# A change to a kernel

A Trainium2 kernel in raw Bass. Each change is traced through the code before it is run; then its result is given, and at the end why.

## The inputs

The reference program's inputs, by name, type and shape:

~~~text
L0_attn_x: float32 [2, 2048, 256]
L0_attn_W_q: float32 [256, 256]
L0_attn_W_k: float32 [256, 256]
L0_attn_W_v: float32 [256, 256]
L0_attn_W_o: float32 [256, 256]
L0_ffn_w_router: float32 [256, 16]
L0_ffn_w_fc: float32 [16, 256, 128]
L0_ffn_w_gate: float32 [16, 256, 128]
L0_ffn_w_proj: float32 [16, 128, 256]
L0_c: float32 [2, 256]
L0_wmod: float32 [256, 1536]
L1_attn_Wq: float32 [256, 256]
L1_attn_Wk: float32 [256, 256]
L1_attn_Wv: float32 [256, 256]
L1_attn_Wo: float32 [256, 256]
L1_ffn_W_qkv: float32 [256, 768]
L1_ffn_b_qkv: float32 [768]
L1_ffn_W_gate: float32 [256, 8]
L1_ffn_b_gate: float32 [8]
L1_ffn_W_experts: float32 [8, 256, 256]
L1_ffn_b_experts: float32 [8, 256]
L1_c: float32 [2, 256]
L1_wmod: float32 [256, 1536]
~~~

## The kernel

This version passes the check below. Parts that the changes do not touch are left out, as marked.

~~~python
from collections import namedtuple
from contextlib import ExitStack
import numpy as np
import concourse.bass as bass
from concourse import mybir
ALU = mybir.AluOpType
ACT = mybir.ActivationFunctionType
AX = mybir.AxisListType
F32 = mybir.dt.float32
BF16 = mybir.dt.bfloat16
F32R = mybir.dt.float32r
I32 = mybir.dt.int32
U32 = mybir.dt.uint32
ds = bass.ds
P = 128
B, T, D = 2, 2048, 256
NH, HD = 16, 16
NT = B * T // P
TPB = T // P
G = 512
TPG = G // P
GPB = T // G
KH = D // P
HG = 4
# ... lines 25 to 27 left out
NPART = 2
NSHIFT = 2
# ... lines 30 to 34 left out
E0, CAP = 16, 256
SLOTS = E0 * B * CAP
E1 = 8
HID = 128
# ... lines 39 to 43 left out
def allocators(ctx, nc, tag):
# ... lines 45 to 53 left out
    return (lambda name, shape, dt=F32: ctx.enter_context(nc.sbuf_tensor(f"{tag}_{name}", shape, dt)),
            lambda name, shape, dt=F32: ctx.enter_context(nc.psum_tensor(f"{tag}_{name}", shape, dt)),
# ... lines 56 to 58 left out
def group_of(b, q):
    return b * GPB + q
# ... lines 61 to 65 left out
        sb, pb, sem = allocators(ctx, nc, "mod")
# ... lines 67 to 73 left out
        cols = pb("mod_cols", [P, 512])
        rows = pb("mod_rows", [P, 2 * B, 512])
        consts_loaded, c_loaded, w_loaded = sem("consts_loaded"), sem("c_loaded"), sem("w_loaded")
        c_exp, c_step, silu_ready, rows_ready = sem("c_exp"), sem("c_step"), sem("silu_ready"), sem("rows_ready")
        cols_done, gates_done, mod_step = sem("cols_done"), sem("gates_done"), sem("mod_step")
        no_shift_set, no_shift_stored = sem("no_shift_set"), sem("no_shift_stored")
        block = ctx.enter_context(nc.Block())
# ... lines 81 to 92 left out
        def _(pool):
            nc.gpsimd.memset(no_shift[:], 0.0).then_inc(no_shift_set, 1)
            pool.wait_ge(no_shift_set, 1)
            pool.dma_start(io.q_lo.rearrange("b h r t -> (b h) r t")[:, 0:NSHIFT], no_shift[:]).then_inc(no_shift_stored, 16)
            pool.wait_ge(no_shift_stored, 16)
        @block.scalar
        def _(act):
            act.wait_ge(c_loaded, 16)
            nc.scalar.activation(sig[:], cT[:], ACT.Exp, scale=-1.0).then_inc(c_exp, 1)
# ... lines 102 to 159 left out
def ln_buffers(ctx, nc, tag, ring=1):
    sb, pb, sem = allocators(ctx, nc, tag)
    return named(
        stats=sb("ln_stats", [P, TPG, 6]), mv=sb("ln_mv", [P, TPG, 2]), std=sb("ln_std", [P, TPG]),
        rstd=sb("ln_rstd", [P, TPG]), z=sb("ln_z", [P, TPG, D]), hT=sb("ln_hT", [P, ring * KH, G]),
        zT=pb("ln_zT", [P, KH, G]),
        stats_done=sem("ln_stats_done"), var_ready=sem("ln_var_ready"), std_ready=sem("ln_std_ready"),
        rstd_ready=sem("ln_rstd_ready"), z_ready=sem("ln_z_ready"), zT_ready=sem("ln_zT_ready"),
        h_ready=sem("ln_h_ready"))
# ... lines 169 to 189 left out
        for half in range(KH):
# ... lines 191 to 195 left out
def ln_shift(nc, act, m, ln, n, b, layer, which, h_free=lambda: None, slot=0):
    act.wait_ge(ln.zT_ready, n + 1)
    h_free()
    for half in range(KH):
        shift = m.modv[:, layer, 2 * which, half, ds(b, 1)]
        scale = m.modv[:, layer, 2 * which + 1, half, ds(b, 1)]
        dst = ln.hT[:, ds(slot * KH + half, 1)].rearrange("p a n -> p (a n)")
        nc.scalar.activation(dst, ln.zT[:, half], ACT.Identity, bias=shift, scale=scale).then_inc(ln.h_ready, 1)
def split_buffers(ctx, nc, tag):
    sb, pb, sem = allocators(ctx, nc, tag)
    return named(
        whole=sb("sp_whole", [P, 4, G]), parts=sb("sp_parts", [P, 4, NPART, G], F32R),
        whole_ready=sem("sp_whole_ready"), hi_ready=sem("sp_hi_ready"),
        lo_ready=sem("sp_lo_ready"), stored=sem("sp_stored"))
def split_scalar_hi(nc, act, sp, n, a):
    act.wait_ge(sp.whole_ready, n * 4 + a + 1)
    act.wait_ge(sp.stored, n * (16 * 4 * NPART))
    nc.scalar.activation(sp.parts[:, a, 0], sp.whole[:, a], ACT.Copy).then_inc(sp.hi_ready, 1)
def split_vector_lo(nc, dve, sp, n, a):
    dve.wait_ge(sp.hi_ready, n * 4 + a + 1)
    nc.vector.tensor_tensor(sp.parts[:, a, 1], sp.whole[:, a], sp.parts[:, a, 0].bitcast(F32), ALU.subtract).then_inc(sp.lo_ready, 1)
# ... lines 217 to 220 left out
        for part, (dram, row0) in enumerate((((io.q_hi, 0), (io.q_lo, NSHIFT)), ((io.k_hi, 0), (io.k_lo, 0)))[a // 2]):
# ... lines 222 to 227 left out
def store_values(sync, io, va, v_copied, v_stored, n, b, q):
    sync.wait_ge(v_copied, n * 2 + 2)
    for g in range(NHG):
        dst = io.v_rows[ds(b, 1), g].rearrange("a p t n -> (a p) t n")[:, ds(q * TPG, TPG)]
        sync.dma_start(dst, va[:, :, g * VROW:(g + 1) * VROW]).then_inc(v_stored, 16)
QR = 4
NB = GPB * NHG
LEAD = 8
MAXI = HG * TPG * 2
FIRST = MAXI + 2 * LEAD
CUTS = 32
NQ, NK, NSH = 16 * 6, 16 * 6, 16 * 2 * NSHIFT
def attention_inputs(ctx, nc, tag):
    sb, _, sem = allocators(ctx, nc, tag)
# ... lines 242 to 245 left out
                 rows_set=sem("rows_set"), slot_ready=sem("slot_ready"), slot_taken=sem("slot_taken"),
# ... lines 247 to 249 left out
    for half in range(2):
# ... lines 251 to 263 left out
        pair, tile, part = maximum_parts(k % MAXI)
        for half in range(2):
# ... lines 266 to 278 left out
        for half in range(2):
# ... lines 280 to 294 left out
def store_shift(eng, io, ai, n, j):
    eng.wait_ge(ai.cols_ready, n + 1)
    eng.dma_start(io.shift, ai.max_cols[:]).then_inc(ai.cols_stored, 16)
    eng.wait_ge(ai.cols_stored, 16 * (n + 1))
    for part in range(NSHIFT):
        for half in range(2):
            row = half * HROWS + SHIFT0 + part
            dst = ai.q[:].bitcast(F32)[row:row + 1, j % QR].rearrange("r p (t b i) -> r (p t) b i", b=P // CUTS, i=CUTS)
            src = io.shift.rearrange("(b r h c) i -> r h c b i", r=NSHIFT, h=2, c=PAIRS * TPG)
            eng.dma_start(dst, src[part:part + 1, half]).then_inc(ai.shift_stored, 16)
def heads_of(dram):
    return dram.rearrange("b (i g p s) c t -> (b i) g s c p t", g=NHG, p=PAIRS, s=2)
def load_queries(eng, io, ai, it, j):
    q_raw, q_hi, q_lo = ai.q[:].bitcast(F32), heads_of(io.q_hi), heads_of(io.q_lo)
    for half in range(2):
        row = half * HROWS
        for row0, rows, dram in ((0, HD, q_hi), (HD, HD, q_hi), (SHIFT0, LOROWS, q_lo)):
            src = dram[ds(it, 1), j // GPB, half].rearrange("a c p t -> (a c) p t")
            eng.dma_start(q_raw[row + row0:row + row0 + rows, j % QR],
                          src[:, :, (j % GPB) * G:(j % GPB + 1) * G]).then_inc(ai.q_loaded[j % QR], 16)
def load_keys(eng, io, ai, k, it, g):
    k_hi, k_lo = heads_of(io.k_hi), heads_of(io.k_lo)
    for half in range(2):
        row = half * HROWS
        for row0, dram in ((0, k_hi), (HD, k_lo), (SHIFT0 + NSHIFT, k_hi)):
            src = dram[ds(it, 1), g, half].rearrange("a c p t -> (a c) p t")
            eng.dma_start(k[:].bitcast(F32)[row + row0:row + row0 + HD], src).then_inc(ai.k_loaded[g % 2], 16)
def store_and_load_ahead(sync, io, ai, va, v_copied, v_stored, sp, paired):
    for q in range(GPB):
        n = GPB + q
        store_values(sync, io, va, v_copied, v_stored, n, 1, q)
        split_store(sync, io, sp, n, 1, q, paired=paired)
        if q == 0:
            sync.wait_ge(sp.stored, GPB * 16 * 4 * NPART)
            load_keys(sync, io, ai, ai.k[0], 0, 0)
        else:
            load_queries(sync, io, ai, 0, q - 1)
    store_shift(sync, io, ai, 0, 0)
# ... lines 333 to 339 stand in the diff
        prod = sb("prod", [P, 4, G])
        va = sb("va", [P, TPG, NH * AUG])
        qk_ps = pb("qk_ps", [P, 4, G])
        v_ps = pb("v_ps", [P, TPG, D])
        loaded, ones_set = sem("loaded"), sem("ones_set")
        qk_ready, v_ready, v_copied, v_stored = sem("qk_ready"), sem("v_ready"), sem("v_copied"), sem("v_stored")
        prod_ready = sem("prod_ready")
        block = ctx.enter_context(nc.Block())
        @block.sync
        def _(sync):
            sync.dma_start(w_qk[:], io.l0_wqk).then_inc(loaded, 16)
# ... lines 351 to 367 stand in the diff
            ln_stats(nc, dve, m, ln, 0, 0)
# ... lines 369 to 406 stand in the diff
                        dst = va[:, 2 * pair:2 * pair + 2].rearrange("p t (h c) -> p t h c", c=AUG)[:, :, :, 0:HD]
# ... lines 408 to 414 stand in the diff
            pe.wait_ge(loaded, 64)
            with pe.Fori(0, B * GPB // 2) as i:
                for slot in range(2):
                    n = 2 * i + slot
                    h = ln.hT[:, slot * KH:(slot + 1) * KH]
                    pe.wait_ge(ln.h_ready, n * KH + KH)
# ... lines 421 to 436 left out
NG = NHG
# ... lines 438 to 441 left out
def softmax_attention(nc, m, io, ai, tag, zero_slots=False, last=False):
    with ExitStack() as ctx:
        sb, pb, sem = allocators(ctx, nc, tag)
# ... lines 445 to 458 left out
        slot_ready, slot_taken, rows_set, shift_stored = ai.slot_ready, ai.slot_taken, ai.rows_set, ai.shift_stored
        o_copied, inv_ready, o_ready = sem("o_copied"), sem("inv_ready"), sem("o_ready")
        o_stored, att_loaded = sem("o_stored"), sem("att_loaded")
        att_scaled, x_added, out_stored = sem("att_scaled"), sem("x_added"), sem("out_stored")
        zeros = sb("zeros", [P, ZEROS])
        zero_ready, slots_zeroed = sem("zero_ready"), sem("slots_zeroed")
        NIT = B * NHG // NG
# ... lines 466 to 469 left out
        block = ctx.enter_context(nc.Block())
# ... lines 471 to 476 left out
        att_rows = io.att_rows.rearrange("b (q k i) (g h c) -> b g h q i k c", q=GPB, i=32, g=NG, h=HG)
# ... lines 478 to 482 left out
        def load_result(eng, n, it, q):
            rows = io.att_rows[ds(it, 1), q * G:(q + 1) * G].rearrange("a (t p) d -> p (a t) d", p=P)
            dst = m.att[:, ds(it, 1), q * TPG:(q + 1) * TPG].rearrange("p a t d -> p (a t) d")
            eng.wait_ge(o_stored, (n + 1) * 16 * HG)
            eng.dma_start(dst, rows).then_inc(att_loaded, 16)
        @block.sync
        def _(sync):
            load_v(sync, 0, 0)
            with sync.Fori(0, NIT) as it:
                ahead = (it + 1) % NIT
                for j in range(NB):
# ... lines 494 to 496 left out
                    if j % GPB == 0:
                        g = j // GPB + 1
                        load_keys(sync, io, ai, k_sb[g % 2], it if g < NG else ahead, g % NG)
                        sync.wait_ge(pv_done, n * KT)
                        load_v(sync, it if g < NG else ahead, g % NG)
# ... lines 502 to 512 stand in the diff
                sync.wait_ge(k_loaded[g], NK * (NIT * NG // 2 + (g == 0)))
                sync.wait_ge(v_loaded[g], 16 * (NIT * NG // 2 + (g == 0)))
            sync.wait_ge(shift_stored, NSH * (NIT * NB + 1))
        @block.gpsimd
        def _(pool):
            set_shift_rows(nc, k_sb[1], ai)
            if zero_slots:
                pool.wait_ge(rows_set, 4)
                nc.gpsimd.memset(zeros[:], 0.0).then_inc(zero_ready, 1)
                pool.wait_ge(zero_ready, 1)
                pool.wait_ge(exp_done, KT * HG)
                flat = io.slot_rows.rearrange("(p n) d -> p (n d)", p=P)
                for k in range(SLOTS * D // P // ZEROS):
                    pool.dma_start(flat[:, k * ZEROS:(k + 1) * ZEROS], zeros[:]).then_inc(slots_zeroed, 16)
# ... lines 527 to 544 stand in the diff
            def maxima(used, r, j, k, it2):
                if k == 0:
                    pe.wait_ge(q_loaded[j % QR], NQ * (it2 * (NB // QR) + j // QR + 1))
                    if j % GPB == 0:
                        g = j // GPB
                        if g == 1:
                            pe.wait_ge(rows_set, 4)
                        pe.wait_ge(k_loaded[g % 2], NK * (it2 * (NG // 2) + g // 2 + 1))
                pe.wait_ge(slot_taken, used - 1)
                pair, tile, part = maximum_parts(k)
                for half in range(2):
                    rows = slice(half * HROWS, half * HROWS + XROWS)
# ... lines 557 to 675 left out
def wo_buffers(ctx, nc, tag, aT_ps=None, y_ps=None):
    sb, pb, sem = allocators(ctx, nc, tag)
    return named(
        a=sb("wo_a", [P, TPG, D]), aT=sb("wo_aT", [P, KH, G]), y=sb("wo_y", [P, TPG, D]), w=sb("wo_w", [P, KH, D]),
        aT_ps=pb("wo_aT_ps", [P, KH, G]) if aT_ps is None else aT_ps,
        y_ps=pb("wo_y_ps", [P, TPG, D]) if y_ps is None else y_ps,
# ... lines 682 to 687 left out
        for half in range(KH):
# ... lines 689 to 694 left out
        for kh in range(KH):
# ... lines 696 to 702 left out
    for half in range(KH):
# ... lines 704 to 707 left out
        gate = m.gates[:, layer, 0, ds(b, 1)].broadcast_to([P, 2, D])
# ... lines 709 to 711 left out
        xs = m.x[:, ds(n * TPG + 2 * pair, 2)]
# ... lines 713 to 716 left out
    sb, pb, sem = allocators(ctx, nc, tag)
# ... lines 718 to 725 left out
def route_vector(nc, dve, m, rt, n, logits_ps, bias=None):
# ... lines 727 to 759 left out
    steps_done()
    for k in range(2):
        step(nc.vector.tensor_tensor(rt.hot[:, k], wide(rt.idx_f[:, :, k]),
# ... lines 763 to 769 stand in the diff
        w, w_gated, w_router = sb("w", [P, KH, D]), sb("w_gated", [P, B, KH, D]), sb("w_router", [P, KH, E0])
        aT, hT = sb("aT", [P, KH, G]), sb("hT", [P, 2, KH, G])
        stats, mv = sb("stats", [P, 2, TPG, 6]), sb("mv", [P, N, TPG, 2])
        std, rstd = sb("std", [P, N, TPG]), sb("rstd", [P, N, TPG])
# ... lines 774 to 785 stand in the diff
        loaded, w_ready, ones_set = sem("loaded"), sem("w_ready"), sem("ones_set")
        a_turned, aT_copied, y_ready, x_added = sem("a_turned"), sem("aT_copied"), sem("y_ready"), sem("x_added")
# ... lines 788 to 799 stand in the diff
            for b in range(B):
                pool.wait_ge(put_ready, 2 * b + 2)
                for k in range(2):
                    for t in range(TPB):
# ... lines 804 to 819 stand in the diff
                pe.wait_ge(x_added, n * 2)
                for t in range(TPG):
                    for kh in range(KH):
# ... lines 823 to 839 left out
                last.then_inc(logits_ready, 1)
            def count(b):
                pe.wait_ge(chosen_ready, 2 * b + 2)
# ... lines 843 to 851 stand in the diff
            turn(0)
            for s in range(N):
# ... lines 854 to 868 stand in the diff
                act.wait_ge(a_turned, n + 1)
                act.wait_ge(y_ready, n * 2)
                for half in range(KH):
                    nc.scalar.activation(aT[:, half], aT_ps[:, half], ACT.Copy).then_inc(aT_copied, 1)
# ... lines 873 to 875 left out
            def shift(n):
                act.wait_ge(zT_ready, n + 1)
                if n >= 2:
                    act.wait_ge(logits_ready, n - 1)
                for half in range(KH):
                    nc.scalar.activation(hT[:, n % 2, half], zT_ps[:, half], ACT.Identity, bias=m.modv[:, 0, 2, half, n // GPB:n // GPB + 1],
                                         scale=m.modv[:, 0, 3, half, n // GPB:n // GPB + 1]).then_inc(h_ready, 1)
# ... lines 883 to 886 left out
            for s in range(N):
# ... lines 888 to 891 left out
                if s >= 1:
                    shift(s - 1)
# ... lines 894 to 899 stand in the diff
            def step_done(*instructions):
                for ins in instructions:
                    ins.then_inc(step, 1)
                    done[0] += 1
                dve.wait_ge(step, done[0])
            def add(n):
                for pair in range(2):
                    dve.wait_ge(y_ready, n * 2 + pair + 1)
                    xs = m.x[:, n * TPG + 2 * pair:n * TPG + 2 * pair + 2]
# ... lines 909 to 930 left out
            def choose(b):
# ... lines 932 to 941 left out
                for k in range(2):
                    nc.vector.tensor_tensor(m.chosen[:, b, k], wide(idx_f[:, :, k]), m.iota[:].unsqueeze(1).broadcast_to([P, TPB, E0]),
                                            ALU.is_equal).then_inc(chosen_ready, 1)
                dve.wait_ge(chosen_ready, 2 * b + 2)
# ... lines 946 to 963 stand in the diff
                step_done(nc.vector.tensor_tensor(over[:], over[:], base[:], ALU.add),
                          nc.vector.tensor_scalar(spot[:, 1], pos[:], float(CAP), None, ALU.min))
                step_done(nc.vector.tensor_tensor(spot[:, 0], over[:], pos[:], ALU.add),
                          nc.vector.tensor_tensor(spot[:, 1], spot[:, 1], base[:], ALU.add))
                nc.vector.tensor_copy(put_at[:, b].rearrange("p k t -> p (k t)"), spot[:, 0]).then_inc(put_ready, 1)
                nc.vector.tensor_copy(m.get_at[:, b].rearrange("p k t -> p (k t)"), spot[:, 1]).then_inc(put_ready, 1)
                dve.wait_ge(put_ready, 2 * b + 2)
            dve.wait_ge(loaded, 32)
            for b in range(B):
                for kh in range(KH):
# ... lines 974 to 1094 stand in the diff
        ln = ln_buffers(ctx, nc, "lin")
        HV = NHH * AUG
        HW = P // HG
# ... lines 1098 to 1109 left out
        va = sb("va", [P, 2, NH * AUG])
# ... lines 1111 to 1117 left out
        loaded, ones_set = sem("loaded"), sem("ones_set")
        qk_ready, qk_copied = sem("qk_ready"), sem("qk_copied")
        one_ready, state_read = sem("one_ready"), sem("state_read")
        kv_ready, k_copied, v_copied = sem("kv_ready"), sem("k_copied"), sem("v_copied")
# ... lines 1122 to 1124 left out
        block = ctx.enter_context(nc.Block())
        TB1 = TPB + 1
        @block.sync
        def _(sync):
            sync.dma_start(w_qk[:], io.l1_wqk).then_inc(loaded, 16)
            sync.dma_start(w_v[:], io.l1_wv).then_inc(loaded, 16)
            sync.dma_start(head_of[:], io.head_of).then_inc(loaded, 16)
            sync.dma_start(parity[:], io.parity).then_inc(loaded, 16)
            sync.dma_start(wo.w[:], io.l1_wo).then_inc(loaded, 16)
# ... lines 1134 to 1357 left out
def project_layer1_ffn(nc, m, io, ai):
    with ExitStack() as ctx:
        sb, pb, sem = allocators(ctx, nc, "ffn1")
        ln, sp, rt = ln_buffers(ctx, nc, "ffn1", ring=2), split_buffers(ctx, nc, "ffn1"), route_buffers(ctx, nc, "ffn1", E1)
# ... lines 1362 to 1367 left out
        va = sb("va", [P, TPG, NH * AUG])
# ... lines 1369 to 1377 left out
        loaded, ones_set = sem("loaded"), sem("ones_set")
        qk_ready, v_ready, v_copied, v_stored = sem("qk_ready"), sem("v_ready"), sem("v_copied"), sem("v_stored")
        share_ready, comb_ready, combT_ready, combT_copied = sem("share_ready"), sem("comb_ready"), sem("combT_ready"), sem("combT_copied")
        bias_ready, ex_ready, acc_step, gated, x_added = sem("bias_ready"), sem("ex_ready"), sem("acc_step"), sem("gated"), sem("x_added")
        w_hi_ready, w_lo_ready, h_hi_ready, h_lo_ready = sem("w_hi_ready"), sem("w_lo_ready"), sem("h_hi_ready"), sem("h_lo_ready")
        NACC = E1 + 1
        block = ctx.enter_context(nc.Block())
# ... lines 1385 to 1397 left out
        def _(pool):
            nc.gpsimd.memset(va[:].rearrange("p t (h c) -> p (t h) c", c=AUG)[:, :, HD:AUG], 1.0).then_inc(ones_set, 1)
            pool.wait_ge(ones_set, 1)
            set_shift_rows(nc, ai.k[0], ai)
# ... lines 1402 to 1487 left out
        def _(dve):
# ... lines 1489 to 1500 left out
            with dve.Fori(0, B) as b:
                with dve.Fori(0, GPB) as q:
# ... lines 1503 to 1512 left out
                    for pair in range(2):
                        dve.wait_ge(v_ready, n * 2 + pair + 1)
                        for t in (2 * pair, 2 * pair + 1):
                            ins = nc.vector.tensor_tensor(va[:, t].rearrange("p (h c) -> p h c", c=AUG)[:, :, 0:HD],
# ... lines 1517 to 1547 left out
    sb, _, sem = allocators(ctx, nc, "all")
# ... lines 1549 to 1552 left out
    m.ident, m.ident_b = sb("ident", [P, P]), sb("ident_b", [P, P], BF16)
    m.triu, m.triu_b = sb("triu", [P, P]), sb("triu_b", [P, P], BF16)
    m.iota, m.eps = sb("iota", [P, E0]), sb("eps", [P, 1])
    m.modv = sb("modv", [P, 2, 4, KH, B])
    m.gates = sb("gates", [P, 2, 2, B, D])
    m.top_p = sb("top_p", [P, B, 2, TPB])
    m.get_at = sb("get_at", [P, B, 2, TPB], I32)
    m.chosen = sb("chosen", [P, B, 2, TPB, E0], BF16)
    return m
def build_program(nc, tensors, out):
    dram = lambda name, shape, dt=F32: nc.dram_tensor(name, shape, dt).ap()
    io = named(out=out, **tensors,
               q_hi=dram("q_hi", [B, NH, HD, T]), q_lo=dram("q_lo", [B, NH, LOROWS, T]),
               k_hi=dram("k_hi", [B, NH, HD, T]), k_lo=dram("k_lo", [B, NH, HD, T]),
               shift=dram("shift", [P, CUTS]),
               att_rows=dram("att_rows", [B, T, D]),
               v_rows=dram("v_rows", [B, NHG, P, TPB, VROW]),
               slot_rows=dram("slot_rows", [SLOTS, D]), slot_out=dram("slot_out", [SLOTS, D]))
    with ExitStack() as ctx:
        m = declare_state(nc, ctx)
        load_and_modulate(nc, m, io)
# ... lines 1574 to 1585 stand in the diff
            project_layer1_ffn(nc, m, io, ai)
            with nc.sbuf_tensor("att1", [P, B, TPB, D], F32) as att:
                m.att = att
# ... lines 1589 to 1637 left out
~~~

## The check

Each version is built for the chip and then run in the instruction-level simulator with its race detector on. The run must end, and the outputs must be finite and agree with the reference within bounds. A version can fail by a data race, a semaphore race, a deadlock, NaN or inf, wrong values, a read of memory that it has not written, or a refusal by the build. The simulator fills memory that was never written with NaN and refuses most reads of bytes that still belong to an earlier tile. The race detector takes semaphore waits and drains, with what follows from them, as order. Queue order serves between TensorE's matmuls and transposes, except in the row-tile case below; on another engine it does not order a compute instruction's write after an earlier compute instruction's read, whatever the distance. It also counts as data races, when nothing orders them, two engines on one PSUM bank and 32-partition quadrant, reads included; two matmuls from different row tiles of one tiling mode into one bank and quadrant; and two Pool instructions in which different Q7 cores both read or both write the same 16 partitions, the cores being counted from each operand's start partition. A wait on an engine's compute instruction covers its earlier compute instructions. Most reads of SBUF or PSUM bytes last written under another tensor's name are refused, padding included.

## Change 1, to the kernel above

~~~diff
--- before.py
+++ after.py
@@ -333,7 +333,12 @@
 def project_layer0(nc, m, io, ai):
     with ExitStack() as ctx:
         sb, pb, sem = allocators(ctx, nc, "qkv0")
-        ln, sp = ln_buffers(ctx, nc, "qkv0", ring=2), split_buffers(ctx, nc, "qkv0")
+        ln = ln_buffers(ctx, nc, "qkv0", ring=2)
+        whole, parts = sb("whole", [P, 2, 4, G]), sb("parts", [P, 2, 4, NPART, G], F32R)
+        whole_ready, hi_ready, lo_ready = sem("whole_ready"), sem("hi_ready"), [sem(f"lo_ready{r}") for r in range(2)]
+        stored = [sem(f"stored{r}") for r in range(2)]
+        PAIRS_OF = B * GPB // 2
+        place = lambda i, slot: (2 * i + slot, i // (GPB // 2), i % (GPB // 2) * 2 + slot)
         w_qk = sb("w_qk", [P, KH, 4 * P])
         w_v = sb("w_v", [P, KH, D])
         cos, sin = sb("cos", [P, T]), sb("sin", [P, T])
@@ -351,17 +356,43 @@
             sync.dma_start(w_v[:], io.l0_wv).then_inc(loaded, 16)
             sync.dma_start(cos[:], io.cos).then_inc(loaded, 16)
             sync.dma_start(sin[:], io.sin).then_inc(loaded, 16)
-            with sync.Fori(0, GPB) as q:
-                store_values(sync, io, va, v_copied, v_stored, q, 0, q)
-                split_store(sync, io, sp, q, 0, q, paired=True)
-            store_and_load_ahead(sync, io, ai, va, v_copied, v_stored, sp, paired=True)
+            def store_group(i, slot):
+                n, b, q = place(i, slot)
+                store_values(sync, io, va, v_copied, v_stored, n, b, q)
+                for a in range(4):
+                    sync.wait_ge(lo_ready[slot], i * 4 + a + 1)
+                    for part, (dram, row0) in enumerate((((io.q_hi, 0), (io.q_lo, NSHIFT)), ((io.k_hi, 0), (io.k_lo, 0)))[a // 2]):
+                        rows = dram[ds(b, 1)].rearrange("a h c t -> (a h) c t")[:, row0:row0 + HD, ds(q * G, G)]
+                        dst = rows[:, a % 2 * (HD // 2):(a % 2 + 1) * (HD // 2)]
+                        sync.dma_start(dst, parts[:, slot, a, part].bitcast(F32)).then_inc(stored[slot], 16)
+            with sync.Fori(0, GPB // 2) as i:
+                for slot in range(2):
+                    store_group(i, slot)
+            for q in range(GPB):
+                store_group(GPB // 2 + q // 2, q % 2)
+                if q == 0:
+                    for slot in range(2):
+                        sync.wait_ge(stored[slot], GPB // 2 * 16 * 4 * NPART)
+                    load_keys(sync, io, ai, ai.k[0], 0, 0)
+                else:
+                    load_queries(sync, io, ai, 0, q - 1)
+            store_shift(sync, io, ai, 0, 0)
             sync.wait_ge(v_stored, B * GPB * 16 * NHG)
-            sync.wait_ge(sp.stored, B * GPB * 16 * 4 * NPART)
+            for slot in range(2):
+                sync.wait_ge(stored[slot], PAIRS_OF * 16 * 4 * NPART)
         @block.gpsimd
         def _(pool):
             nc.gpsimd.memset(va[:].rearrange("p t (h c) -> p (t h) c", c=AUG)[:, :, HD:AUG], 1.0).then_inc(ones_set, 1)
             pool.wait_ge(ones_set, 1)
             set_shift_rows(nc, ai.k[0], ai)
+            pool.wait_ge(ones_set, 1)
+            with pool.Fori(0, PAIRS_OF) as i:
+                for slot in range(2):
+                    n = 2 * i + slot
+                    for a in range(4):
+                        pool.wait_ge(hi_ready, n * 4 + a + 1)
+                        nc.gpsimd.tensor_tensor(parts[:, slot, a, 1], whole[:, slot, a], parts[:, slot, a, 0].bitcast(F32),
+                                                ALU.subtract).then_inc(lo_ready[slot], 1)
         @block.vector
         def _(dve):
             dve.wait_ge(m.x_loaded[0], 16)
@@ -369,38 +400,40 @@
             ln_normalize(nc, dve, m, ln, 0, 0, lambda: None)
             dve.wait_ge(loaded, 64)
             dve.wait_ge(m.x_loaded[1], 16)
-            with dve.Fori(0, B) as b:
-                with dve.Fori(0, GPB) as q:
-                    n = group_of(b, q)
+            with dve.Fori(0, PAIRS_OF) as i:
+                for slot in range(2):
+                    n, b, q = place(i, slot)
                     _, tile = next_group(b, q)
                     ln_stats(nc, dve, m, ln, n + 1, tile)
                     ln_normalize(nc, dve, m, ln, n + 1, tile, lambda: None)
                     c, s = cos[:, ds(q * G, G)], sin[:, ds(q * G, G)]
                     for a in range(2):
                         dve.wait_ge(qk_ready, n * 4 + 2 * a + 2)
-                        dve.wait_ge(sp.whole_ready, n * 4 + 2 * a)
+                        dve.wait_ge(whole_ready, n * 4 + 2 * a)
                         for r, (src, by) in enumerate(((0, c), (1, s), (0, s), (1, c))):
                             nc.vector.tensor_tensor(prod[:, r], qk_ps[:, 2 * a + src], by, ALU.mult).then_inc(prod_ready, 1)
                         dve.wait_ge(prod_ready, n * 8 + 4 * a + 4)
-                        dve.wait_ge(sp.lo_ready, n * 4)
-                        nc.vector.tensor_tensor(sp.whole[:, 2 * a], prod[:, 0], prod[:, 1], ALU.subtract).then_inc(sp.whole_ready, 1)
-                        nc.vector.tensor_tensor(sp.whole[:, 2 * a + 1], prod[:, 2], prod[:, 3], ALU.add).then_inc(sp.whole_ready, 1)
-                    for a in range(4):
-                        split_vector_lo(nc, dve, sp, n, a)
+                        dve.wait_ge(lo_ready[slot], i * 4)
+                        nc.vector.tensor_tensor(whole[:, slot, 2 * a], prod[:, 0], prod[:, 1], ALU.subtract).then_inc(whole_ready, 1)
+                        nc.vector.tensor_tensor(whole[:, slot, 2 * a + 1], prod[:, 2], prod[:, 3], ALU.add).then_inc(whole_ready, 1)
             take_first_maxima(nc, dve, ai, qk_ps)
         @block.scalar
         def _(act):
             act.wait_ge(ones_set, 1)
             ln_root(nc, act, m, ln, 0)
             ln_shift(nc, act, m, ln, 0, 0, 0, 0)
-            with act.Fori(0, B) as b:
-                with act.Fori(0, GPB) as q:
-                    n = group_of(b, q)
+            def split_hi(i, slot, a):
+                act.wait_ge(whole_ready, (2 * i + slot) * 4 + a + 1)
+                act.wait_ge(stored[slot], i * (16 * 4 * NPART))
+                nc.scalar.activation(parts[:, slot, a, 0], whole[:, slot, a], ACT.Copy).then_inc(hi_ready, 1)
+            with act.Fori(0, PAIRS_OF) as i:
+                for slot in range(2):
+                    n, b, q = place(i, slot)
                     b_next, _ = next_group(b, q)
                     ln_root(nc, act, m, ln, n + 1)
                     for a in range(2):
-                        split_scalar_hi(nc, act, sp, n, a)
-                    ln_shift(nc, act, m, ln, n + 1, b_next, 0, 0, lambda: act.wait_ge(v_ready, n * 2), (n + 1) % 2)
+                        split_hi(i, slot, a)
+                    ln_shift(nc, act, m, ln, n + 1, b_next, 0, 0, lambda: act.wait_ge(v_ready, n * 2), 1 - slot)
                     act.wait_ge(v_stored, n * (16 * NHG))
                     for pair in range(2):
                         act.wait_ge(v_ready, n * 2 + pair + 1)
@@ -408,7 +441,7 @@
                         src = v_ps[:, 2 * pair:2 * pair + 2].rearrange("p t (h c) -> p t h c", c=HD)
                         nc.scalar.activation(dst, src, ACT.Copy).then_inc(v_copied, 1)
                     for a in range(2, 4):
-                        split_scalar_hi(nc, act, sp, n, a)
+                        split_hi(i, slot, a)
         @block.tensor
         def _(pe):
             ln_tensor(nc, pe, m, ln, 0)
@@ -502,11 +535,14 @@
                     if j > 0:
                         store_result(sync, n - 1, it, j - 1)
                     store_shift(sync, io, ai, n + 1, (j + 1) % NB)
-                    if j > (NG - 1) * GPB:
+                    if last and j > (NG - 1) * GPB:
                         load_result(sync, n - 1, it, j - 1 - (NG - 1) * GPB)
                 store_result(sync, n, it, NB - 1)
-                load_result(sync, n, it, GPB - 1)
-            sync.wait_ge(att_loaded, NIT * GPB * 16)
+                if last:
+                    load_result(sync, n, it, GPB - 1)
+            sync.wait_ge(o_stored, NIT * NB * 16 * HG)
+            if last:
+                sync.wait_ge(att_loaded, NIT * GPB * 16)
             for r in range(QR):
                 sync.wait_ge(q_loaded[r], NQ * (B * NHG * GPB // QR + (r < 3)))
             for g in range(2):
@@ -527,18 +563,15 @@
                 pool.wait_ge(slots_zeroed, 16 * (SLOTS * D // P // ZEROS))
             if last:
                 out = io.out.rearrange("(t p) d -> p t d", p=P)
-                with pool.Fori(0, B) as b:
-                    for q in range(GPB):
-                        i = b * GPB + q
-                        att = m.att[:, ds(b, 1), q * TPG:(q + 1) * TPG].rearrange("p a t d -> p (a t) d")
-                        gate = m.gates[:, 1, 1, ds(b, 1)].broadcast_to([P, TPG, D])
-                        pool.wait_ge(att_loaded, (i + 1) * 16)
-                        nc.gpsimd.tensor_tensor(att, att, gate, ALU.mult).then_inc(att_scaled, 1)
-                        pool.wait_ge(att_scaled, i + 1)
-                        xs = m.x[:, ds(i * TPG, TPG)]
-                        nc.gpsimd.tensor_tensor(xs, xs, att, ALU.add).then_inc(x_added, 1)
-                        pool.wait_ge(x_added, i + 1)
-                        pool.dma_start(out[:, ds(i * TPG, TPG)], xs).then_inc(out_stored, 16)
+                for i in range(B * GPB):
+                    att, xs = m.att[:, i // GPB, i % GPB * TPG:(i % GPB + 1) * TPG], m.x[:, i * TPG:(i + 1) * TPG]
+                    gate = m.gates[:, 1, 1, i // GPB].unsqueeze(1).broadcast_to([P, TPG, D])
+                    pool.wait_ge(att_loaded, (i + 1) * 16)
+                    nc.gpsimd.tensor_tensor(att, att, gate, ALU.mult).then_inc(att_scaled, 1)
+                    pool.wait_ge(att_scaled, i + 1)
+                    nc.gpsimd.tensor_tensor(xs, xs, att, ALU.add).then_inc(x_added, 1)
+                    pool.wait_ge(x_added, i + 1)
+                    pool.dma_start(out[:, i * TPG:(i + 1) * TPG], xs).then_inc(out_stored, 16)
                 pool.wait_ge(out_stored, 16 * B * GPB)
         @block.tensor
         def _(pe):
@@ -763,7 +796,7 @@
                                      m.iota[:, 0:E].unsqueeze(1).broadcast_to([P, TPG, E]), ALU.is_equal))
     steps_done()
     assert done[0] == ROUTE_STEPS
-def finish_attention0_and_dispatch(nc, m, io):
+def finish_layer0(nc, m, io):
     with ExitStack() as ctx:
         sb, pb, sem = allocators(ctx, nc, "post0")
         N, S = B * GPB, 2 * TPB
@@ -774,12 +807,10 @@
         aT_ps, y_ps, zT_ps = pb("aT_ps", [P, KH, G]), pb("y_ps", [P, TPG, D]), pb("zT_ps", [P, KH, G])
         logits_ps = pb("logits_ps", [P, B, 2, TPB, E0])
         upto_ps = aT_ps[:, 0].rearrange("p (s e) -> p s e", e=E0)
-        tile_ps = aT_ps[:, 1].rearrange("p (s e) -> p s e", e=E0)
         probs, logits = sb("probs", [P, TPB, E0]), sb("logits", [P, TPB, E0])
         exps, mx, tot = sb("exps", [P, TPB, E0]), sb("mx", [P, TPB]), sb("tot", [P, TPB])
         top, idx, idx_f = sb("top", [P, TPB, 8]), sb("idx", [P, TPB, 8], U32), sb("idx_f", [P, TPB, 2])
         ones = sb("ones", [P, P], BF16)
-        before = [sb(f"before{i}", [P, S, E0]) for i in range(2)]
         place = sb("place", [P, S, E0])
         pos, base, over, spot = sb("pos", [P, S]), sb("base", [P, S]), sb("over", [P, S]), sb("spot", [P, 2, S])
         put_at = sb("put_at", [P, B, 2, TPB], I32)
@@ -788,12 +819,55 @@
         stats_done, var_ready, std_ready, rstd_ready = sem("stats_done"), sem("var_ready"), sem("std_ready"), sem("rstd_ready")
         z_ready, zT_ready, h_ready, logits_ready = sem("z_ready"), sem("zT_ready"), sem("h_ready"), sem("logits_ready")
         shifted, exp_ready, chosen_ready, counted, count_read = sem("shifted"), sem("exp_ready"), sem("chosen_ready"), sem("counted"), sem("count_read")
-        step, put_ready, rows_put = sem("step"), sem("put_ready"), sem("rows_put")
+        step, put_ready, rows_put = sem("step"), sem("put_ready"), [sem(f"rows_put{b}") for b in range(B)]
+        ITEMS, RING, IT = B * E0, 4, CAP // P
+        rows = sb("rows", [P, RING, IT, D])
+        EH = E0 // 2
+        w_gf, w_pr = sb("w_gf", [P, E0, KH, 2 * HID]), sb("w_pr", [P, E0, D])
+        att = sb("att", [P, GPB, TPG, D])
+        att_in, w_in = [sem(f"att_in{r}") for r in range(GPB)], sem("w_in")
+        slot_hT = sb("slot_hT", [P, 2, KH, CAP])
+        act_gate, hid = sb("act_gate", [P, 2, CAP]), sb("hid", [P, 2, CAP])
+        y = sb("y", [P, RING, IT, D])
+        rT_ps = y_ps[:].rearrange("p (r h) n -> p r h n", r=2)
+        gf_ps = zT_ps[:].rearrange("p r (v n) -> p r v n", v=2)
+        out_ps = aT_ps[:].rearrange("p r (t n) -> p r t n", t=IT)
+        item_loaded, item_stored = [sem(f"item_loaded{r}") for r in range(RING)], [sem(f"item_stored{r}") for r in range(RING)]
+        turned, shift_ready, gf_ready, silu_ready, hid_ready = sem("turned"), sem("shift_ready"), sem("gf_ready"), sem("silu_ready"), sem("hid_ready")
+        out_ready, y_scaled = sem("out_ready"), sem("y_scaled")
+        tiles = lambda dram: dram.rearrange("(e t p) d -> e p t d", e=E0, p=P)
         block = ctx.enter_context(nc.Block())
         @block.sync
         def _(sync):
+            def load_rows(b, q):
+                sync.dma_start(att[:, q], io.att_rows[b, q * G:(q + 1) * G].rearrange("(t p) d -> p t d", p=P)).then_inc(att_in[q], 16)
             sync.dma_start(w[:], io.l0_wo).then_inc(loaded, 16)
+            load_rows(0, 0)
             sync.dma_start(w_router[:], io.w_router).then_inc(loaded, 16)
+            for q in range(1, GPB):
+                load_rows(0, q)
+            gate_fc = io.w_gate_fc.rearrange("e p k n -> p e k n")
+            weights = [(w_gf[:, 0:EH], gate_fc[:, 0:EH]), (w_gf[:, EH:E0], gate_fc[:, EH:E0]), (w_pr[:], io.w_proj.rearrange("e p n -> p e n"))]
+            for q in range(GPB):
+                if q < len(weights):
+                    sync.dma_start(*weights[q]).then_inc(w_in, 16)
+                sync.wait_ge(a_turned, q + 1)
+                load_rows(1, q)
+            def load(i):
+                b, e, r = i // E0, i % E0, i % RING
+                if e == 0:
+                    sync.wait_ge(rows_put[b], 16 * 2 * TPB)
+                sync.dma_start(rows[:, r], tiles(io.slot_rows)[e][:, b * IT:(b + 1) * IT]).then_inc(item_loaded[r], 16)
+            for i in range(RING):
+                load(i)
+            for i in range(ITEMS):
+                b, e, r = i // E0, i % E0, i % RING
+                sync.wait_ge(y_scaled, i + 1)
+                sync.dma_start(tiles(io.slot_out)[e][:, b * IT:(b + 1) * IT], y[:, r]).then_inc(item_stored[r], 16)
+                if i + RING < ITEMS:
+                    load(i + RING)
+            for r in range(RING):
+                sync.wait_ge(item_stored[r], 16 * (ITEMS // RING))
         @block.gpsimd
         def _(pool):
             nc.gpsimd.memset(ones[:], 1.0).then_inc(ones_set, 1)
@@ -804,16 +878,17 @@
                         nc.gpsimd.indirect_dma_start(
                             out=io.slot_rows, out_offset=bass.IndirectOffsetOnAxis(ap=put_at[:, b, k, t:t + 1], axis=0),
                             in_=m.z_all[:, b * TPB + t], in_offset=None,
-                            bounds_check=SLOTS - 1, oob_is_err=False).then_inc(rows_put, 16)
-            pool.wait_ge(rows_put, 16 * B * 2 * TPB)
+                            bounds_check=SLOTS - 1, oob_is_err=False).then_inc(rows_put[b], 16)
+            for b in range(B):
+                pool.wait_ge(rows_put[b], 16 * 2 * TPB)
         @block.tensor
         def _(pe):
             def turn(n):
-                b, tile = n // GPB, n % GPB * TPG
+                pe.wait_ge(att_in[n % GPB], 16 * (n // GPB + 1))
                 pe.wait_ge(aT_copied, n * KH)
                 for t in range(TPG):
                     for half in range(KH):
-                        last = nc.tensor.transpose(aT_ps[:, half, t * P:(t + 1) * P], m.att[:, b, tile + t, half * P:(half + 1) * P], m.ident[:])
+                        last = nc.tensor.transpose(aT_ps[:, half, t * P:(t + 1) * P], att[:, n % GPB, t, half * P:(half + 1) * P], m.ident[:])
                 last.then_inc(a_turned, 1)
             def project(n):
                 pe.wait_ge(aT_copied, n * KH + KH)
@@ -843,9 +918,37 @@
                 pe.wait_ge(aT_copied, N * KH)
                 if b:
                     pe.wait_ge(count_read, b)
-                hot = m.chosen[:, b].rearrange("p k t e -> p (k t e)")
-                nc.tensor.matmul(aT_ps[:, 0], m.triu_b[:], hot, start=True, stop=True)
-                nc.tensor.matmul(aT_ps[:, 1], ones[:], hot, start=True, stop=True).then_inc(counted, 1)
+                hot = m.chosen[:, b].rearrange("p k t e -> p (k t) e")
+                last = nc.tensor.matmul(aT_ps[:, 0], m.triu_b[:], hot.rearrange("p s e -> p (s e)"), start=True, stop=False, skip_group_check=True)
+                for s in range(S - 1):
+                    last = nc.tensor.matmul(upto_ps[:, s + 1:S], ones[:], hot[:, s:s + 1].broadcast_to([P, S - 1 - s, E0]),
+                                            start=False, stop=(s == S - 2), skip_group_check=True)
+                last.then_inc(counted, 1)
+            def turn_item(i):
+                r = i % RING
+                pe.wait_ge(item_loaded[r], 16 * (i // RING + 1))
+                if i >= 2:
+                    pe.wait_ge(shift_ready, (i - 1) * KH)
+                for t in range(IT):
+                    for half in range(KH):
+                        last = nc.tensor.transpose(rT_ps[:, i % 2, half, t * P:(t + 1) * P], rows[:, r, t, half * P:(half + 1) * P], m.ident[:])
+                last.then_inc(turned, 1)
+            def gate_fc(i):
+                pe.wait_ge(shift_ready, (i + 1) * KH)
+                if i >= 2:
+                    pe.wait_ge(hid_ready, i - 1)
+                for v in range(2):
+                    for kh in range(KH):
+                        last = nc.tensor.matmul(gf_ps[:, i % 2, v], w_gf[:, i % E0, kh, v * HID:(v + 1) * HID], slot_hT[:, i % 2, kh],
+                                                start=(kh == 0), stop=(kh == KH - 1))
+                last.then_inc(gf_ready, 1)
+            def project_item(i):
+                pe.wait_ge(hid_ready, i + 1)
+                if i >= 2:
+                    pe.wait_ge(y_scaled, i - 1)
+                for t in range(IT):
+                    last = nc.tensor.matmul(out_ps[:, i % 2, t], hid[:, i % 2, t * P:(t + 1) * P], w_pr[:, i % E0], start=True, stop=True)
+                last.then_inc(out_ready, 1)
             pe.wait_ge(loaded, 32)
             pe.wait_ge(w_ready, B * KH)
             pe.wait_ge(ones_set, 1)
@@ -854,15 +957,29 @@
                 if s + 1 < N:
                     turn(s + 1)
                 project(s)
+                if s == N - 1:
+                    count(0)
                 if s >= 1:
                     turn_normed(s - 1)
                 if s >= 2:
                     route(s - 2)
             turn_normed(N - 1)
             route(N - 2)
-            count(0)
             route(N - 1)
             count(1)
+            pe.wait_ge(x_added, N * 2)
+            pe.wait_ge(w_in, 48)
+            turn_item(0)
+            turn_item(1)
+            pe.wait_ge(h_ready, N * KH)
+            gate_fc(0)
+            pe.wait_ge(count_read, B)
+            for i in range(ITEMS):
+                if i + 2 < ITEMS:
+                    turn_item(i + 2)
+                if i + 1 < ITEMS:
+                    gate_fc(i + 1)
+                project_item(i)
         @block.scalar
         def _(act):
             def copy_turned(n):
@@ -894,6 +1011,26 @@
                 root(s)
             shift(N - 1)
             exponents(1)
+            def shift_item(i):
+                b = i // E0
+                act.wait_ge(turned, i + 1)
+                if i >= 2:
+                    act.wait_ge(gf_ready, i - 1)
+                for half in range(KH):
+                    nc.scalar.activation(slot_hT[:, i % 2, half], rT_ps[:, i % 2, half], ACT.Identity, bias=m.modv[:, 0, 2, half, b:b + 1],
+                                         scale=m.modv[:, 0, 3, half, b:b + 1]).then_inc(shift_ready, 1)
+            def silu(i):
+                act.wait_ge(gf_ready, i + 1)
+                if i >= 2:
+                    act.wait_ge(hid_ready, i - 1)
+                nc.scalar.activation(act_gate[:, i % 2], gf_ps[:, i % 2, 0], ACT.Silu).then_inc(silu_ready, 1)
+            shift_item(0)
+            shift_item(1)
+            silu(0)
+            for i in range(1, ITEMS):
+                if i + 1 < ITEMS:
+                    shift_item(i + 1)
+                silu(i)
         @block.vector
         def _(dve):
             done = [0]
@@ -946,18 +1083,9 @@
             def positions(b):
                 hot = m.chosen[:, b].rearrange("p k t e -> p (k t) e")
                 dve.wait_ge(counted, b + 1)
-                step_done(nc.vector.memset(before[0][:, 0], 0.0),
-                          nc.vector.tensor_copy(before[0][:, 1:S], tile_ps[:, 0:S - 1]))
-                src, d = 0, 1
-                while d < S:
-                    a, c = before[src], before[1 - src]
-                    step_done(nc.vector.tensor_tensor(c[:, d:S], a[:, d:S], a[:, 0:S - d], ALU.add),
-                              nc.vector.tensor_copy(c[:, 0:d], a[:, 0:d]))
-                    src, d = 1 - src, 2 * d
-                nc.vector.tensor_tensor(place[:], upto_ps, before[src][:], ALU.add).then_inc(count_read, 1)
+                nc.vector.tensor_tensor(place[:], upto_ps, hot, ALU.mult).then_inc(count_read, 1)
                 dve.wait_ge(count_read, b + 1)
-                step_done(nc.vector.tensor_tensor(place[:], place[:], hot, ALU.mult),
-                          nc.vector.tensor_scalar(base[:].rearrange("p (k t) -> p k t", k=2), idx_f[:].rearrange("p t k -> p k t"),
+                step_done(nc.vector.tensor_scalar(base[:].rearrange("p (k t) -> p k t", k=2), idx_f[:].rearrange("p t k -> p k t"),
                                                   float(B * CAP), float(b * CAP - 1), ALU.mult, ALU.add))
                 step_done(nc.vector.reduce_sum(pos[:], place[:], AX.X))
                 step_done(nc.vector.tensor_scalar(over[:], pos[:], float(CAP), float(2 * SLOTS), ALU.is_gt, ALU.mult))
@@ -974,121 +1102,33 @@
                     nc.vector.tensor_tensor(w_gated[:, b, kh], w[:, kh], m.gates[:, 0, 0, b], ALU.mult).then_inc(w_ready, 1)
             for n in range(N):
                 add(n)
+                if n == N - 1:
+                    positions(0)
                 normalize(n)
                 if n == N - 3:
                     shift_logits(0)
                 if n == N - 2:
                     choose(0)
-            positions(0)
             shift_logits(1)
             choose(1)
             positions(1)
-def run_experts(nc, m, io):
-    with ExitStack() as ctx:
-        sb, pb, sem = allocators(ctx, nc, "moe")
-        ET = B * CAP // P
-        NSL = B * CAP
-        rows = sb("rows", [P, 2, ET, D])
-        w_gf = sb("w_gf", [P, 2, KH, 2 * HID])
-        w_pr = sb("w_pr", [P, 2, D])
-        hT = sb("hT", [P, KH, NSL])
-        act_gate = sb("act_gate", [P, NSL])
-        hid = sb("hid", [P, NSL])
-        y = sb("y", [P, 2, ET, D])
-        rT_ps, gf_ps, y_ps = pb("rT_ps", [P, KH, NSL]), pb("gf_ps", [P, 2, NSL]), pb("y_ps", [P, ET, D])
-        loaded = [sem(f"loaded{r}") for r in range(2)]
-        stored = [sem(f"stored{r}") for r in range(2)]
-        turned, h_ready, gf_ready, silu_ready, hid_ready = sem("turned"), sem("h_ready"), sem("gf_ready"), sem("silu_ready"), sem("hid_ready")
-        y_ready, y_scaled = sem("y_ready"), sem("y_scaled")
-        block = ctx.enter_context(nc.Block())
-        tiles = lambda dram: dram.rearrange("(e t p) d -> e p t d", e=E0, p=P)
-        @block.sync
-        def _(sync):
-            def load(e, r):
-                sync.dma_start(rows[:, r], tiles(io.slot_rows)[ds(e, 1)].rearrange("a p t d -> (a p) t d")).then_inc(loaded[r], 16)
-                sync.dma_start(w_gf[:, r], io.w_gate_fc[ds(e, 1)].rearrange("a p k n -> (a p) k n")).then_inc(loaded[r], 16)
-                sync.dma_start(w_pr[:, r], io.w_proj[ds(e, 1)].rearrange("a p n -> (a p) n")).then_inc(loaded[r], 16)
-            for r in range(2):
-                load(r, r)
-            with sync.Fori(0, E0 // 2 - 1) as i:
-                for r in range(2):
-                    sync.wait_ge(y_ready, (i * 2 + r + 1) * 2)
-                    load(i * 2 + r + 2, r)
-        @block.gpsimd
-        def _(pool):
-            with pool.Fori(0, E0 // 2) as i:
-                for r in range(2):
-                    e = i * 2 + r
-                    pool.wait_ge(y_scaled, e * 2 + 2)
-                    pool.dma_start(tiles(io.slot_out)[ds(e, 1)].rearrange("a p t d -> (a p) t d"), y[:, r]).then_inc(stored[r], 16)
-            for r in range(2):
-                pool.wait_ge(stored[r], 16 * (E0 // 2))
-        @block.tensor
-        def _(pe):
-            def turn(e, i, r):
-                pe.wait_ge(loaded[r], 48 * (i + 1))
-                pe.wait_ge(h_ready, e * 2 * KH)
-                for t in range(ET):
-                    for half in range(KH):
-                        last = nc.tensor.transpose(rT_ps[:, half, t * P:(t + 1) * P], rows[:, r, t, half * P:(half + 1) * P], m.ident[:])
-                last.then_inc(turned, 1)
-            def expert(i, r, last_one=False):
-                e = i * 2 + r
-                pe.wait_ge(h_ready, (e + 1) * 2 * KH)
-                pe.wait_ge(hid_ready, e)
-                for v in range(2):
-                    for kh in range(KH):
-                        last = nc.tensor.matmul(gf_ps[:, v], w_gf[:, r, kh, v * HID:(v + 1) * HID], hT[:, kh],
-                                                start=(kh == 0), stop=(kh == KH - 1))
-                    last.then_inc(gf_ready, 1)
-                if not last_one:
-                    turn(e + 1, i + r, 1 - r)
-                pe.wait_ge(hid_ready, e + 1)
-                pe.wait_ge(y_scaled, e * 2)
-                for t in range(ET):
-                    last = nc.tensor.matmul(y_ps[:, t], hid[:, t * P:(t + 1) * P], w_pr[:, r], start=True, stop=True)
-                    if t % 2:
-                        last.then_inc(y_ready, 1)
-            turn(0, 0, 0)
-            with pe.Fori(0, E0 // 2 - 1) as i:
-                for r in range(2):
-                    expert(i, r)
-            expert(E0 // 2 - 1, 0)
-            expert(E0 // 2 - 1, 1, last_one=True)
-        @block.scalar
-        def _(act):
-            def shift(e):
-                act.wait_ge(turned, e + 1)
-                act.wait_ge(gf_ready, e * 2)
-                for half in range(KH):
-                    for b in range(B):
-                        cols = slice(b * CAP, (b + 1) * CAP)
-                        nc.scalar.activation(hT[:, half, cols], rT_ps[:, half, cols], ACT.Identity,
-                                             bias=m.modv[:, 0, 2, half, b:b + 1],
-                                             scale=m.modv[:, 0, 3, half, b:b + 1]).then_inc(h_ready, 1)
-            def silu(e):
-                act.wait_ge(gf_ready, e * 2 + 1)
-                act.wait_ge(hid_ready, e)
-                nc.scalar.activation(act_gate[:], gf_ps[:, 0], ACT.Silu).then_inc(silu_ready, 1)
-            shift(0)
-            with act.Fori(0, E0 - 1) as e:
-                silu(e)
-                shift(e + 1)
-            silu(E0 - 1)
-        @block.vector
-        def _(dve):
-            with dve.Fori(0, E0 // 2) as i:
-                for r in range(2):
-                    e = i * 2 + r
-                    dve.wait_ge(silu_ready, e + 1)
-                    dve.wait_ge(gf_ready, e * 2 + 2)
-                    dve.wait_ge(y_ready, e * 2)
-                    nc.vector.tensor_tensor(hid[:], act_gate[:], gf_ps[:, 1], ALU.mult).then_inc(hid_ready, 1)
-                    dve.wait_ge(stored[r], i * 16)
-                    for b in range(B):
-                        dve.wait_ge(y_ready, e * 2 + b + 1)
-                        gate = m.gates[:, 0, 1, b].unsqueeze(1).broadcast_to([P, 2, D])
-                        nc.vector.tensor_tensor(y[:, r, 2 * b:2 * b + 2], y_ps[:, 2 * b:2 * b + 2], gate, ALU.mult).then_inc(y_scaled, 1)
+            def hidden(i):
+                dve.wait_ge(silu_ready, i + 1)
+                if i >= 2:
+                    dve.wait_ge(out_ready, i - 1)
+                nc.vector.tensor_tensor(hid[:, i % 2], act_gate[:, i % 2], gf_ps[:, i % 2, 1], ALU.mult).then_inc(hid_ready, 1)
+            def scale(i):
+                b, r = i // E0, i % RING
+                dve.wait_ge(out_ready, i + 1)
+                if i >= RING:
+                    dve.wait_ge(item_stored[r], 16 * (i // RING))
+                gate = m.gates[:, 0, 1, b].unsqueeze(1).broadcast_to([P, IT, D])
+                nc.vector.tensor_tensor(y[:, r], out_ps[:, i % 2], gate, ALU.mult).then_inc(y_scaled, 1)
+            hidden(0)
+            for i in range(ITEMS):
+                if i + 1 < ITEMS:
+                    hidden(i + 1)
+                scale(i)
 def linear_attention(nc, m, io):
     with ExitStack() as ctx:
         sb, pb, sem = allocators(ctx, nc, "lin")
@@ -1574,12 +1614,10 @@
         with ExitStack() as layer:
             ai = attention_inputs(layer, nc, "att_in0")
             project_layer0(nc, m, io, ai)
-            m.z_all = layer.enter_context(nc.sbuf_tensor("z_all", [P, NT, D], F32))
-            with nc.sbuf_tensor("att0", [P, B, TPB, D], F32) as att:
-                m.att = att
-                softmax_attention(nc, m, io, ai, "att_l0", zero_slots=True)
-                finish_attention0_and_dispatch(nc, m, io)
-            run_experts(nc, m, io)
+            softmax_attention(nc, m, io, ai, "att_l0", zero_slots=True)
+        with nc.sbuf_tensor("z_all", [P, NT, D], F32) as z_all:
+            m.z_all = z_all
+            finish_layer0(nc, m, io)
         linear_attention(nc, m, io)
         with ExitStack() as layer:
             ai = attention_inputs(layer, nc, "att_in1")
~~~

### Trace

1. The hunks, in order.
- `project_layer0`: `sp` becomes two-slot `whole`/`parts`, with `lo_ready[slot]` and `stored[slot]`. Stores go through `store_group`, the low-part subtract moves from DVE to Pool, and the DVE/ACT loops run over `i` and `slot`.
- `softmax_attention`: `load_result` and the `att_loaded` wait run only if `last`. An `o_stored` wait is added and the Pool tail is unrolled.
- `finish_layer0`: absorbs `run_experts`. New SBUF: `rows`, `w_gf`, `w_pr`, `att`, `slot_hT`, `act_gate`, `hid`, `y`. PSUM views: `rT_ps`=`y_ps`, `gf_ps`=`zT_ps`, `out_ps`=`aT_ps`. `rows_put` is split per batch.
- `count`/`positions`: the prefix sum moves into matmuls, and `count(0)` and `positions(0)` move earlier.
- `build_program`: `att0` goes; `z_all` opens after the layer scope closes.

2. Slots in `project_layer0`. `place(1,1)`=(3,0,3) and `place(2,0)`=(4,1,0), so n=b·4+q.
- `whole[:, slot]` is rewritten after `lo_ready[slot] >= i*4`. That covers the Pool reads of trip i-1, and each of those waited `hi_ready`, which covers ACT's reads.
- `parts` is rewritten by ACT after `stored[slot] >= i*128` (8 DMAs × 16 per group). Pool's write follows through `hi_ready`.
- `prod` is reused after `whole_ready >= n*4+2a`.
- The final waits are 4·128=512 per slot.

3. Can `stored[slot] >= 256` on sync at q==0 be met by different increments? Group n=4 (i=2, slot 0) has just been issued on `stored[0]`. Its stores waited `lo_ready[0]>=9`, then `hi_ready>=17`, then ACT's `stored[0]>=256`, so 256 was passed before they were issued. `stored[1]` has exactly 256 issued. The passing code has the same count: `GPB*128` with group 4 in flight, closed by the same chain.

4. Cycle test. ACT needs `v_stored >= n*…` from `store_values(n-1)`, which sync issues after the stores of group n-2. Those need only Pool's work on n-2. No cycle forms. Pool runs `set_shift_rows` first; its body is left out.

5. The Pool subtract writes `parts[:, slot, a, 1]`, of dtype F32R, from SBUF operands on 128 partitions. The Trainium skill does not say whether GpSimd may write float32r. All operands start at partition 0, so each Q7 core stays on its own 16 partitions. Neighbouring instructions touch different `a`, and slot reuse is ordered by step 2.

6. Attention. `o_stored >= NIT*NB*16*HG` agrees with `load_result`'s `(n+1)*16*HG` at the last n. `att_rows` has therefore landed before the block ends. The unrolled tail keeps its waits; the gate goes [P,D] → [P,TPG,D].

7. SBUF in `finish_layer0`, KiB per partition.
- New: `rows` 8, `w_gf` 32, `w_pr` 16, `att` 16, `slot_hT` 4, `act_gate` 2, `hid` 2, `y` 8, total 88.
- Released: `att0` 32, `before` 4, and the `ai` buffers.
- Visible residents: `z_all` 32, `m.x` about 32, `gates` 8, `w_gated` 4, `aT` 4, `hT` 8, `w` 2, and about 12 more.
- The sum is near 190, under about 208. Lines 1549–1552 are left out.

PSUM stays at 2+2+2 banks plus `logits_ps` (2·2·16·16·4 = 4096 B, 2 banks), so 8.

8. `att[:, q]` is reloaded after `a_turned >= q+1`. `turn(4+q)` waits `att_in[q] >= 32`, and `turn(q)` waits 16 before the second load can be issued. `loaded >= 32` and `w_in >= 48` are full counts.

9. `count(0)` now follows `project(7)`. It waits `chosen_ready>=2`, given by `choose(0)` at DVE n=6.
- That needs `route(3)`, issued at s=5, and `exponents(0)` on ACT; those lines are left out, but `choose(0)` keeps its place.
- `aT_copied >= 16` orders ACT's reads of `aT_ps` before the write.
- `positions(0)` follows `add(7)` and waits `counted>=1`. PE owes `add(7)` only `project(7)`, which comes earlier.
- `root(7)` on ACT waits for `add(7)`. `count(0)` needs `copy_turned(7)`, which `project(7)` already needed. No cycle.
- `idx_f` is rewritten only by `choose(1)`, after the `put_ready` wait.

10. Counting values. The first matmul (`start=True`) writes all 512 columns of the bank, so every written-bit is set, and the next 31 matmuls add. Column block s+1… gains the tile total of s, which equals the old exclusive prefix `before`. The last has s=30: output `[31:32]`, broadcast count 1. Each output lies within one bank. The moving operand has a zero step in a later dim, which stays inside the partition. `count(1)` waits `count_read>=1`.

11. First use of the PSUM views.
- `rT_ps`: after `x_added >= 16`.
- `gf_ps`: after `h_ready >= 16`, ACT's last read of `zT_ps`.
- `out_ps`: after `count_read >= 2`.

Bank layout: `rT_ps[:, r]` is 2·256·4 = 2 KiB, one bank per parity, and likewise for `gf_ps` and `out_ps`.

12. Two engines on one bank?
- `gf_ps[r]`: PE writes both `v` and increments once. `silu` reads after `gf_ready>=i+1`, `hidden` after `silu_ready>=i+1`, and `gate_fc(i+2)` waits `hid_ready>=i+1`. The second group's `start` clears bits only after v=0 is complete.
- `rT_ps`: `turn_item(i)` waits `shift_ready>=(i-1)*2`, which is item i-2's two reads.
- `out_ps`: `project_item(i)` waits `y_scaled>=i-1`.

Each bank has one engine at a time.

13. SBUF rings.
- `slot_hT`: `gf_ready>=i-1`.
- `act_gate`: `hid_ready>=i-1`.
- `hid`: `out_ready>=i-1`.
- `y`: `item_stored[r]>=16*(i//4)`.
- `rows[:, r]` is reloaded after `y_scaled>=i+1`, downstream of `turn_item(i)`.
- `item_loaded[r]` has one DMA in flight.

14. Queue orders.
- PE: t0, t1, g0, then per i: t(i+2), g(i+1), p(i).
- ACT: s0, s1, silu0, s2, silu1, s3…
- DVE: h0, h1, sc0, h2, sc1…

At i=0, t2 needs s0. g1 needs s1, and p0 needs h0. s2 needs t2 and g0; silu1 needs g1; h1 needs silu1; sc0 needs p0. At i=1, t3, g2 (s2, h0) and p1 (h1) proceed. t4 at i=2 needs load 4, issued after sc0, and p2 needs sc0. At i=30, g31 needs s31, issued before silu30 and needing t31 from i=29. Each wait points backwards.

15. DRAM. `tiles` gives t=4 per expert; batch b holds tiles 2b and 2b+1. `base` = idx·512 + b·256 − 1 and pos runs 1…256, so batch 0 writes only its own half. Overflow goes out of bounds.
- Load 0 waits `rows_put[0]>=512` and load 16 waits `rows_put[1]>=512`.
- Batch-1 scatters can overlap batch-0 loads of `slot_rows` in time, on disjoint rows. This matters only if the detector takes an indirect write as the whole tensor.
- Item loads cannot start before `positions(0)`, but nothing holds batch 0's loads behind batch 1's scatters.
- Unfilled rows were zeroed in the attention block.

16. Weighing. No wait count disagrees, no cycle appears and no bank is shared. The open risks are the float32r output on GpSimd (a build refusal, which would come first), the unseen part of the space sum, and the batch-1 scatter beside batch-0 loads. The printed lines show none of these to be a fault. The riskiest new access is the load of `slot_rows` beside the scatters, closed by `sync.wait_ge(rows_put[b], 16 * 2 * TPB)` together with the disjoint `base` ranges. The forecast is a pass.

Verdict before the run: it passes the check (chance of passing: 62 in 100).

### Result

The version failed with a data race.

~~~text
RaceCondition: Serialization hazard (Pool instruction with Q7 core 0 writing SBUF partitions 32-47 then Pool instruction with Q7 core 2 writing SBUF partitions 32-47): the earlier instruction is Pool instruction #8 and engine Pool is only synchronized with Pool instructions through #7 when the current instruction issues; two Q7 cores both reading, or both writing, the same 16 SBUF partitions at the same time can corrupt data and hang the Pool engine (seen on trn2 hardware). Make the Pool engine wait for the earlier instruction's completion before it issues the current one.
Earlier instruction:
I-432 :  PL Memset wait:S[qkv0_ones_set]>=1 out=[dt.float32@att_in0_k_sb0_set+131072:[[4096, 2], [1, 4096]]] mode=Const constant=3212836864  update:S[att_in0_rows_set]++1
Current instruction:
I-447 :  PL TensorTensor wait:S[qkv0_hi_ready]>=R[Pool_tmp_444] out=[dt.float32r@qkv0_parts_set+512:[[8192, 128], [1, 512]]] in=[dt.float32@qkv0_whole_set:[[4096, 128], [1, 512]], dt.float32@qkv0_parts_set:[[8192, 128], [1, 512]]] op=AluOpType.subtract  update:S[qkv0_lo_ready0]++1
~~~

## Trying a fix

The earlier Memset belongs to `set_shift_rows(nc, ai.k[0], ai)`: it starts at partition 32 (131072 / 4096), so core 0 writes 32-47, and it raises `rows_set`. The current TensorTensor is the new Pool subtract on `parts`, starting at partition 0, so core 2 writes 32-47. The change added that loop behind `pool.wait_ge(ones_set, 1)`, which the `va` memset had already met; `hi_ready` comes from ACT and says nothing of the `rows_set` memsets. The loop needs their completion. Both calls together must reach 4, as `pool.wait_ge(rows_set, 4)` shows, so the first likely gives 2, one per half. Waiting for 2 once, before the loop, also covers the other half. In `softmax_attention`, the zeroing memset already waits for `rows_set`, and the last-layer tail follows it through `att_loaded`.

~~~diff
--- before.py
+++ after.py
@@ -386,5 +386,5 @@
             pool.wait_ge(ones_set, 1)
             set_shift_rows(nc, ai.k[0], ai)
-            pool.wait_ge(ones_set, 1)
+            pool.wait_ge(ai.rows_set, 2)
             with pool.Fori(0, PAIRS_OF) as i:
                 for slot in range(2):
~~~

The wait puts the shift-row memsets before every Pool subtract, and the subtracts share one partition-to-core mapping among themselves. It depends only on earlier Pool work, so no cycle arises. The count of 2 rests on a left-out body. The larger risk is a fault hidden so far, above all batch 1's scatters into `slot_rows` beside batch 0's loads, should the detector take an indirect write as the whole tensor. A pass is somewhat more likely than not. Chance of passing: 66 in 100.

The patched version passed the check.

The run confirms that a wait for 2 on `rows_set` closes the reported hazard and the check finds no other fault behind it; the patched version was not run on a chip. The patch cures the fault. It gives up only overlap between the shift-row memsets and the first subtract. That 2 covers the whole call, and that `att_loaded` orders the last-layer tail, rest in part on left-out lines.

## Why change 1 failed

The rule comes from the message and the check: in two Pool instructions, different Q7 cores may not both read or both write one 16-partition group unless the later instruction is ordered by waits or drains after the earlier one's completion, even in different tensors. Cores are counted from each operand's start partition.

Before the change, no printed Pool instruction followed `set_shift_rows(nc, ai.k[0], ai)` in its block.

The message reports corruption and hangs on trn2. The Trainium skill, GPSIMD Engine Reference, agrees that consecutive Pool instructions are no barrier. This kernel was not run on a chip.

The trace in hindsight. Step 5 holds for the subtracts alone and stopped too early: "All operands start at partition 0, so each Q7 core stays on its own 16 partitions. Neighbouring instructions touch different `a`". It compared the subtracts only with each other, never with the Pool instruction before the loop. Step 4 noted "Pool runs `set_shift_rows` first; its body is left out" and dropped the matter.

The body was unseen, but three printed signs pointed to it. The added wait duplicates the one two lines above. `softmax_attention`, where it has more Pool work after its own call `set_shift_rows(nc, k_sb[1], ai)` and `zero_slots` is set, first waits `pool.wait_ge(rows_set, 4)`. `store_shift` places shift rows at `half * HROWS + SHIFT0 + part`, which suggests a start away from partition 0.

Step 3's "same count" is loose: the passing code waits for 512 on one semaphore, the change for 256 on each of two. The open risks of step 16 (float32r output, space, scatters beside loads) stand unchanged in the patched version, so the check objects to none of them. Step 16 was also wrong to call the load of `slot_rows` the riskiest new access: the run failed on the new Pool subtract, whose order after `set_shift_rows` is not among its open risks.

To carry over. When a change puts GpSimd compute behind an existing GpSimd instruction, count the Q7 cores from each operand's start partition. Where different cores both read or both write the same 16 partitions, confirm that between the two instructions there is a drain, or a wait that follows from the earlier one's completion, through its own semaphore, a later Pool compute instruction's or a chain of waits. A wait that repeats one already met orders nothing new.
